# A change to a kernel

A Trainium2 kernel in Tile. Each change is traced through the code before it is run; then its result is given, and at the end why.

## The inputs

From the reference program:

~~~python
kernel_name = 'mk_conv_preact_d4_conv_nhwc128_35ac63'
~~~

The reference program's inputs, by name, type and shape:

~~~text
x: float32 [4, 56, 56, 128]
L0_conv_wq: float32 [128, 128]
L0_conv_bq: float32 [128]
L0_conv_wk: float32 [128, 128]
L0_conv_bk: float32 [128]
L0_conv_wv: float32 [128, 128]
L0_conv_bv: float32 [128]
L0_conv_wo: float32 [128, 128]
L0_conv_bo: float32 [128]
L0_conv_w1: float32 [128, 512]
L0_conv_b1: float32 [512]
L0_conv_w2: float32 [512, 128]
L0_conv_b2: float32 [128]
L0_conv_g1: float32 [128]
L0_conv_be1: float32 [128]
L0_conv_g2: float32 [128]
L0_conv_be2: float32 [128]
L1_conv_We: float32 [128, 256]
L1_conv_be: float32 [128]
L1_conv_Wn: float32 [128, 256]
L1_conv_bn: float32 [128]
L2_conv_wK: float32 [2, 1, 32, 16, 16, 2]
L2_conv_wKs: float32 [32, 1]
L2_conv_bKs: float32 [32]
L2_conv_wQ: float32 [2, 1, 32, 16, 16, 2]
L2_conv_wQs: float32 [32, 1]
L2_conv_bQs: float32 [32]
L2_conv_wV: float32 [2, 1, 32, 16, 16, 2]
L2_conv_wVs: float32 [32, 1]
L2_conv_bVs: float32 [32]
L2_conv_wP: float32 [2, 32, 1, 32, 32, 2]
L2_conv_wPs: float32 [1, 32]
L2_conv_bPs: float32 [1]
L2_conv_wM0: float32 [2, 1, 1, 32, 32, 2]
L2_conv_wM0s: float32 [1, 1]
L2_conv_bM0s: float32 [1]
L2_conv_wM1: float32 [2, 1, 1, 32, 32, 2]
L2_conv_wM1s: float32 [1, 1]
L2_conv_bM1s: float32 [1]
L2_conv_norm_g: float32 [6]
L2_conv_norm_b: float32 [6]
L3_conv_W: float32 [128, 128, 3, 1]
L3_conv_b: float32 [128]
~~~

## The kernel

This version passes the check below. Parts that the changes do not touch are left out, as marked.

~~~python
import functools
import math
from contextlib import ExitStack
import numpy as np
import concourse.bacc as bacc
import concourse.bass as bass
import concourse.tile as tile
from concourse import mybir
from concourse.bass_utils import run_bass_kernel_spmd
F32 = mybir.dt.float32
AF = mybir.ActivationFunctionType
ALU = mybir.AluOpType
AX = mybir.AxisListType
PSUM = bass.MemoryType.PSUM
DRAM = bass.MemoryType.DRAM
P = 128
B = 4
HH = 56
TOK = HH * HH
NB = 448
NBLK = TOK // NB
# ... lines 22 to 26 left out
def bc(ap, axis, n):
    ap = ap.unsqueeze(axis)
    shape = list(ap.shape)
    shape[axis] = n
    return ap.to_broadcast(shape)
# ... lines 32 to 71 left out
def load_pack(k, pool, name, pack, owners):
    ap, places = pack
    t = pool.tile(list(ap.shape), F32, name="t_" + name)
    k.nc.sync.dma_start(t, ap)
    for n, shape, c in places:
        v = t[:shape[0], c:c + math.prod(shape[1:])]
        if len(shape) > 2:
            dims = ["d%d" % i for i in range(1, len(shape))]
            v = v.rearrange("p (%s) -> p %s" % (" ".join(dims), " ".join(dims)), **dict(zip(dims, shape[1:])))
        for prefix, owner in owners:
            if n.startswith(prefix):
                setattr(owner, n[len(prefix):], v)
def make_consts(k, pool):
# ... lines 85 to 87 left out
    k.ones = pool.tile([P, P], F32, name="c_ones")
# ... lines 89 to 97 left out
def l0_host(i):
# ... lines 99 to 104 left out
    for n in "qk":
        wt = np.zeros((P, 2, P), f)
# ... lines 107 to 129 left out
def group_norm_stats(k, pool, psum, xt, tag):
# ... lines 131 to 136 left out
    ps = psum.tile([P, 512], F32, tag="mm", name="gn_ps")
    nc.tensor.matmul(ps[:, 0:1], k.g4, mv[:, 0:1], start=True, stop=True)
    mr = pool.tile([P, 2], F32, tag=tag + "mr", name="gn_mr")
# ... lines 140 to 151 left out
def layer_norm(k, pool, psum, src, dst, g, be):
    nc = k.nc
    for j0 in range(0, NBLK, 4):
# ... lines 155 to 157 left out
        for q, j in enumerate(js):
# ... lines 159 to 161 left out
            sq = pool.tile([P, NB], F32, tag="sq", name="ln_sq", bufs=2)
# ... lines 163 to 174 left out
        k.nc.scalar.activation(out, ps, AF.Identity, bias=bias)
# ... lines 176 to 182 left out
def window_attention(k, w, xw, xf):
    nc, tc = k.nc, k.tc
    scale = 1.0 / math.sqrt(32.0)
    with ExitStack() as es:
        big = es.enter_context(tc.tile_pool(name="w_big", bufs=1))
        wk = es.enter_context(tc.tile_pool(name="w_wk", bufs=2))
        ps_s = es.enter_context(tc.tile_pool(name="w_ps_s", bufs=1, space=PSUM))
        psum = es.enter_context(tc.tile_pool(name="w_ps", bufs=2, space=PSUM))
        mr = group_norm_stats(k, wk, psum, xw, "g")
# ... lines 192 to 248 left out
def fast_windows(k, w, xw, xf, mr, beside, Q, K, V, h1, inverse):
    nc, tc = k.nc, k.tc
    scale = 1.0 / math.sqrt(32.0)
    heads = [slice(32 * h, 32 * h + 32) for h in range(4)]
    halves = [slice(0, 64), slice(64, P)]
    N = 8 * WIN
# ... lines 255 to 258 left out
    with ExitStack() as es:
        big = es.enter_context(tc.tile_pool(name="w_big", bufs=1))
        wk = es.enter_context(tc.tile_pool(name="w_wk", bufs=2))
        psum = es.enter_context(tc.tile_pool(name="w_ps", bufs=2, space=PSUM))
# ... lines 263 to 279 left out
        outs, columns, squares, roots, chunk = {}, {}, {}, {}, 0
# ... lines 281 to 311 left out
        def score(g):
# ... lines 313 to 320 left out
            nc.scalar.activation(pT[:, :16 * WIN].rearrange("p (a n) -> p a n", a=2), ss[:, :, :8 * WIN], AF.Exp,
                                 scale=scale, bias=k.wkeys)
        def value(g):
            xg, kT, qd, vd, pT = fixed[g % BUFS]
            o = wk.tile([P, 2, 2, 4, 32], F32, name="w_o", bufs=3)
            for a in range(2):
# ... lines 327 to 335 left out
                nc.vector.tensor_mul(o[:, a].rearrange("p b h d -> p h b d"), po[:, :, :, 0:32], bc(rec, 3, 32))
            outs[g] = o
        def turn(g):
            o = outs.pop(g)
# ... lines 340 to 349 left out
        def output(g):
            pf = bank()
            nc.tensor.matmul(pf[:, :N], w.wo, columns.pop(g).rearrange("p a q b t -> p (a q b t)"), start=True, stop=True)
            evac(k, 1 if late else g, xf[:, g * N:(g + 1) * N], pf[:, :N], w.bvo)
        def central(g):
            pc = bank()
            nc.tensor.matmul(pc[:, :N], k.centre, xf[:, group(g)], start=True, stop=True)
            squares[g] = wk.tile([P, N], F32, name="w_sq")
            nc.scalar.activation(squares[g], pc[:, :N], AF.Square)
            copy(k, late, h1[:, group(g)], pc[:, :N])
        def variance(g):
# ... lines 361 to 364 left out
            nc.tensor.matmul(var[32 * q:32 * q + 32, :N], k.ones_c[:, 0:32], squares.pop(g), start=True, stop=True)
        def root(i):
            nc.scalar.activation(inverse[:, i, :], roots[i][:, :N], AF.Sqrt, scale=1024.0, bias=eps)
# ... lines 368 to 370 left out
        def divide(g):
            q = g % HALF
            pr = bank()
            rows = slice(32 * q, 32 * q + 32)
            nc.tensor.matmul(pr[:, :N], k.ones[rows, :], inverse[rows, g // HALF, :], start=True, stop=True)
            nc.vector.tensor_mul(h1[:, group(g)], h1[:, group(g)], pr[:, :N])
        def attended(g):
            nonlocal chunk
            b = group(g)
            for dst, wt, bias in ((Q, w.fq, w.fbq), (K, w.fk, w.fbk)):
                pm = bank()
                nc.tensor.matmul(pm[:, :N], wt, h1[:, b], start=True, stop=True)
                nc.scalar.activation(dst[:, b], pm[:, :N], AF.Identity, bias=bias)
            while chunk < 25 and (g == NG - 1 or chunk * P + 4 * P <= b.stop):
                pm = bank()
                m = min(4, 25 - chunk)
                for i in range(m):
                    c = chunk + i
                    for o in halves if c == 24 else (slice(0, P),):
                        nc.tensor.matmul(pm[o, i * P:(i + 1) * P], h1[:, c * P:min(c * P + P, TOK)], w.fv,
# ... lines 391 to 393 left out
        steps = beside(bank)
        root_next = False
        def step(root):
            nonlocal root_next
            if root or not root_next:
                root_next = next(steps, None) == "root"
# ... lines 400 to 416 left out
        while not root_next and next(steps, "end") not in ("root", "end"):
            pass
# ... lines 419 to 422 left out
        for _ in steps:
            pass
# ... lines 425 to 428 left out
    def use(banks):
        source.append(banks)
        return finish, len(rest)
    return use
def global_attention(k, w, xf):
    nc, tc = k.nc, k.tc
    scale = 1.0 / math.sqrt(32.0)
    with ExitStack() as es:
        big = es.enter_context(tc.tile_pool(name="a_big", bufs=1))
        wk = es.enter_context(tc.tile_pool(name="a_wk", bufs=3))
        psum = es.enter_context(tc.tile_pool(name="a_ps", bufs=2, space=PSUM))
        h1 = big.tile([P, TOK], F32, tag="h1", name="a_h1")
        layer_norm(k, wk, psum, xf, h1, w.g1, w.be1)
        qa = big.tile([P, 2, 2, TOK], F32, name="a_qa")
        ka = big.tile([P, 2, TOK], F32, name="a_ka")
        for i in range(2):
            nc.gpsimd.memset(qa[64 - 64 * i:128 - 64 * i, :, i, :], 0.0)
        for j in range(NBLK):
            for p in range(2):
# ... lines 448 to 452 left out
                for i in range(2):
                    o = slice(64 * i, 64 * i + 64)
# ... lines 455 to 463 left out
        oT = big.tile([P, TOK], F32, tag="h1", name="a_oT")
        mx7 = big.tile([KC, NKC, 2, NBLK], F32, name="a_mx7")
        for p in range(2):
            rows = slice(0, 97)
            for c in range(NKC):
                cs = slice(c * KC, (c + 1) * KC)
                for j in range(NBLK):
                    for i in range(2):
                        pm = psum.tile([P, 512], F32, tag="mm", name="a_p1")
                        nc.tensor.matmul(pm[:KC, :NB], qa[rows, p, i, cs], ka[rows, p, blk(j)], start=True, stop=True)
                        nc.vector.tensor_reduce(mx7[:, c, i, j:j + 1], pm[:KC, :NB], AX.X, ALU.max)
            mx = wk.tile([KC, NKC, 2], F32, name="a_mx")
            nc.vector.tensor_reduce(mx, mx7, AX.X, ALU.max)
            for j in range(NBLK):
# ... lines 478 to 484 left out
            for j in range(NBLK):
                po = psum.tile([P, 512], F32, tag="acc", name="a_po")
                for c in range(NKC):
                    cs = slice(c * KC, (c + 1) * KC)
# ... lines 489 to 492 left out
                    nc.scalar.activation(pT, ss[:, :, :NB], AF.Exp, scale=scale)
# ... lines 494 to 497 left out
                for i in range(2):
                    d = slice(64 * i + 32, 64 * i + 64)
                    nc.vector.reciprocal(rec[d], po[d, :NB])
                    o = slice(64 * p + 32 * i, 64 * p + 32 * i + 32)
                    nc.vector.tensor_mul(oT[o, blk(j)], po[64 * i:64 * i + 32, :NB], rec[d])
                    nc.scalar.activation(oT[o, blk(j)], oT[o, blk(j)], AF.Identity, bias=w.bv[o])
        for j in range(NBLK):
# ... lines 505 to 510 left out
WHOLE = slice(0, NB)
# ... lines 512 to 514 left out
def fast_layer(k, w, xw, xf, x1, st, beside, mr):
    nc, tc = k.nc, k.tc
    scale = 1.0 / math.sqrt(32.0)
    heads = [slice(32 * h, 32 * h + 32) for h in range(4)]
    half = (slice(0, 64), slice(64, 128))
    with ExitStack() as es:
        big = es.enter_context(tc.tile_pool(name="f_big", bufs=1))
        qT = big.tile([P, TOK], F32, name="f_qT")
        kT = big.tile([P, TOK], F32, name="f_kT")
        va = big.tile([P, 25, P], F32, name="f_va")
        oT = big.tile([P, TOK], F32, name="f_oT")
        inverse = big.tile([P, 2, 8 * WIN], F32, name="f_inverse")
        use = fast_windows(k, w, xw, xf, mr, beside, qT, kT, va, oT, inverse)
        ring = es.enter_context(tc.tile_pool(name="f_ring", bufs=1)).tile([P, RING, NB], F32, name="f_ring")
        wk = es.enter_context(tc.tile_pool(name="f_wk", bufs=2))
        pm = es.enter_context(tc.tile_pool(name="f_ps", bufs=1, space=PSUM)).tile([P, 8, 512], F32, name="f_pm")
# ... lines 531 to 533 left out
        blocks = [Env() for _ in range(NBLK)]
        queue, ready = [], []
        def by_ones(j):
            return LAST_ONES if j == NBLK - 1 else BY_ONES
# ... lines 538 to 564 left out
        def value(j, c, part):
            e = blocks[j]
            e.po = pm[:, 7, :]
            for h in range(4):
                o = half[h % 2] if c == 24 else slice(0, P)
# ... lines 570 to 575 left out
        def values(room):
            while ready and room > 0:
                j, c, part = ready.pop(0)
                if room == 1 and part == WHOLE:
                    part = slice(0, NB // 2)
                    ready.insert(0, (j, c, slice(NB // 2, NB)))
# ... lines 582 to 584 left out
        def remainder(j):
            ss = bank(0)
            for h in range(4):
                nc.tensor.matmul(ss[half[h % 2], h // 2, :NB], kT[heads[h], 24 * P:TOK], qT[heads[h], blk(j)],
                                 start=True, stop=True)
            blocks[j].p24 = wk.tile([P, 2, NB], F32, name="f_p24")
            nc.scalar.activation(blocks[j].p24, ss[:, 0:2, :NB], AF.Exp, scale=scale)
        def finish(j, left=None):
            e = blocks[j]
            pd = bank(j < NBLK - 1)
            for n, p in enumerate([e.acc] + [slots(j, c) for c in by_ones(j)]):
                for h in range(4):
                    nc.tensor.matmul(pd[heads[h], 0, :NB], k.ones[:, 0:32], p[:, h, :], start=(n == 0), stop=False)
# ... lines 598 to 600 left out
            for h in range(4):
                o = half[h % 2]
                nc.tensor.matmul(pd[heads[h], 0, :NB], k.ones[o, 0:32], e.p24[o, h // 2, :], start=False, stop=True)
# ... lines 604 to 612 left out
            if j == NBLK - 1:
# ... lines 614 to 617 left out
        def centre(i, n):
            pc = pm[:, n, :NB]
            nc.tensor.matmul(pc, k.centre, xf[:, blk(i)], start=True, stop=True)
            nc.scalar.activation(qT[:, blk(i)], pc, AF.Square)
            nc.scalar.copy(oT[:, blk(i)], pc)
        def deviation(i0, m, n):
# ... lines 624 to 627 left out
            nc.scalar.activation(r, pm[:32 * m, n, :NB], AF.Sqrt, scale=1024.0, bias=eps[:32 * m])
            nc.vector.reciprocal(r, r)
        def divide(i0, m, n):
            for q in range(m):
                rows = slice(32 * q, 32 * q + 32)
                nc.tensor.matmul(pm[:, n + q, :NB], k.ones[rows, :], kT[rows, blk(i0)], start=True, stop=True)
# ... lines 634 to 636 left out
        N = 8 * WIN
        parts = [slice(wi * N, (wi + 1) * N) for wi in range(8)]
        made = {}
        def hidden(wi):
            hT = made[wi] = ring[:, 4 * (wi % 2):4 * (wi % 2) + 4, :N]
            for f in range(4):
                nc.tensor.matmul(pm[:, f, :N], w.f1[:, f * P:(f + 1) * P], oT[:, parts[wi]], start=True, stop=True)
                nc.scalar.activation(hT[:, f, :], pm[:, f, :N], AF.Gelu, bias=w.fb1[:, f:f + 1])
# ... lines 645 to 652 left out
        def result(wi):
            ts, hT = parts[wi], made.pop(wi)
# ... lines 655 to 673 left out
        with tc.manual_schedule(engines={mybir.EngineType.PE, mybir.EngineType.Activation, mybir.EngineType.DVE}):
            t, special, n_bank = 0, 0, 0
            def scores(n):
# ... lines 677 to 685 left out
                nc.scalar.activation(ring[:, slot:slot + m, :], ss[:, :m, :NB], AF.Exp, scale=scale)
                for q in range(t // 4, (t + m) // 4):
                    queue.append((*divmod(q, 24), WHOLE))
# ... lines 689 to 702 left out
            while t < 96 * NBLK:
# ... lines 704 to 709 left out
                if special < NBLK and t >= 96 * special + 7 and (not special or hasattr(blocks[special - 1], "raw")):
# ... lines 711 to 715 left out
                    if not j:
                        ready.append((0, 24, WHOLE))
                    else:
                        started = hasattr(blocks[j], "po")
                        finish(j - 1, j if started else None)
                        if not started:
                            ready.append((j, 24, WHOLE))
            last = NBLK - 1
# ... lines 724 to 726 left out
                values(4)
            copied = finish(last)
            divide(0, 4, 4)
            copied()
            centre(4, 2)
            hidden(0)
            hidden(1)
            result(0)
            nc.tensor.matmul(pm[:, 5, :NB], w.wo, oT[:, blk(last)], start=True, stop=True)
            output(last, pm[:, 5, :NB])
            centre(5, 6)
            hidden(2)
            centre(6, 7)
            result(1)
            deviation(4, 3, 5)
            hidden(3)
            result(2)
            divide(4, 3, 5)
            for wi in range(3, 8):
                if wi < 7:
                    hidden(wi + 1)
                result(wi)
# ... lines 749 to 756 stand in the diff
        for f in range(4):
# ... lines 758 to 765 stand in the diff
            setattr(w, n, f)
        w.fb1 = pool.tile([P, 4], F32, name="w_fb1")
        nc.vector.tensor_add(w.fb1, ps[:, 4:8], w.b1)
# ... lines 769 to 774 stand in the diff
    for j in range(NBLK):
        nc.vector.bn_stats(st[:, j, :], x[:, blk(j)])
        yield
    mv = wk.tile([P, 2], F32, name="i_mv")
    nc.vector.bn_aggr(mv, st.rearrange("p a b -> p (a b)"))
    ps = psum.tile([P, 512], F32, tag="mm", name="i_ps")
    nc.tensor.matmul(ps[:, 0:1], k.g4, mv[:, 0:1], start=True, stop=True)
    yield
    mr = k.mr[:, b, :]
    t = wk.tile([P, 2], F32, name="i_t")
    nc.vector.tensor_copy(mr[:, 0:1], ps[:, 0:1])
    nc.vector.tensor_sub(t[:, 0:1], mv[:, 0:1], mr[:, 0:1])
    nc.vector.scalar_tensor_tensor(t[:, 0:1], t[:, 0:1], t[:, 0:1], mv[:, 1:2], ALU.mult, ALU.add)
    nc.tensor.matmul(ps[:, 1:2], k.g4, t[:, 0:1], start=True, stop=True)
    nc.scalar.activation(t[:, 1:2], ps[:, 1:2], AF.Sqrt, bias=k.eps)
    yield
# ... lines 791 to 807 stand in the diff
            q = n % 4
            if q == 0:
# ... lines 810 to 848 stand in the diff
            nc.tensor.matmul(ps[:, layer, i, 1, :], bias, k.ident, start=not layer, stop=True)
    yield
# ... lines 851 to 857 stand in the diff
        norm = wk.tile([1, 2, 2, 4], F32, name="z_norm%d" % layer, bufs=1)
        both, limit = bounds[layer]
        nc.vector.tensor_reduce(norm, both.rearrange("p i a (h d) -> p i a h d", h=4), AX.X, ALU.add)
        bounds[layer] = norm, limit
    yield
def scores_are_small(k, bounds, pool, wk):
    nc = k.nc
    most = wk.tile([1, 2, 4], F32, name="z_most", bufs=1)
    for layer, (norm, limit) in enumerate(bounds):
        if not layer:
            nc.vector.tensor_scalar_mul(norm[:, :, 0, :], norm[:, :, 0, :], k.longest)
        nc.scalar.activation(norm, norm, AF.Sqrt)
        nc.vector.tensor_add(norm[:, :, 0, :], norm[:, :, 0, :], norm[:, :, 1, :])
        nc.vector.scalar_tensor_tensor(most[:, layer, :], norm[:, 0, 0, :], 1.0 / limit, norm[:, 1, 0, :],
                                       ALU.mult, ALU.mult)
    top = wk.tile([1, 1], F32, name="z_top1", bufs=1)
    nc.vector.tensor_reduce(top, most.rearrange("p a h -> p (a h)"), AX.X, ALU.max)
    k.small = pool.tile([1, 1], mybir.dt.int32, name="z_small")
    nc.vector.tensor_scalar(k.small, top, math.sqrt(32.0), None, ALU.is_lt)
    return nc.values_load(k.small[0:1, 0:1], min_val=0, max_val=1)
def mlp(k, w, xf, xw, x1, st):
    nc, tc = k.nc, k.tc
    N = 8 * WIN
    with ExitStack() as es:
        big = es.enter_context(tc.tile_pool(name="m_big", bufs=1))
        wk = es.enter_context(tc.tile_pool(name="m_wk", bufs=2))
        psum = es.enter_context(tc.tile_pool(name="m_ps", bufs=2, space=PSUM))
        y = big.tile([P, TOK], F32, name="m_y")
        parts = [slice(wi * N, (wi + 1) * N) for wi in range(8)]
        def hidden(ts):
            hT = wk.tile([P, 4, N], F32, name="m_hT")
            for f in range(4):
                ph = psum.tile([P, 512], F32, tag="mm", name="m_ph", bufs=4)
                nc.tensor.matmul(ph[:, :N], w.f1[:, f * P:(f + 1) * P], y[:, ts], start=True, stop=True)
                nc.scalar.activation(hT[:, f, :], ph[:, :N], AF.Gelu, bias=w.fb1[:, f:f + 1])
# ... lines 893 to 895 left out
        squares, roots = {}, {}
        root = wk.tile([P, 1], F32, name="m_root")
        nc.scalar.activation(root, k.eps, AF.Sqrt)
        def central(wi):
# ... lines 900 to 902 left out
            squares[wi] = wk.tile([P, N], F32, name="m_sq", bufs=3)
            if wi < 4:
                nc.scalar.activation(squares[wi], pc[:, :N], AF.Square)
                nc.vector.tensor_copy(yb, pc[:, :N])
            else:
                nc.scalar.copy(yb, pc[:, :N])
                nc.gpsimd.tensor_mul(squares[wi], yb, yb)
        def deviation(wi):
            pv = psum.tile([P, 512], F32, tag="v", name="m_pv")
            nc.tensor.matmul(pv[:, :N], k.ones_c, squares.pop(wi), start=True, stop=True)
            roots[wi] = wk.tile([P, N], F32, name="m_r", bufs=8)
            nc.scalar.activation(roots[wi], pv[:, :N], AF.Sqrt, bias=k.eps)
        def divide(wi):
            if wi < 8:
                r = roots.pop(wi)
# ... lines 918 to 938 left out
        ahead = hidden(parts[0])
        for wi, ts in enumerate(parts):
            hT = ahead
            if wi < 7:
                ahead = hidden(parts[wi + 1])
# ... lines 944 to 965 left out
def edge_layer(k, w, x1, st):
# ... lines 967 to 969 left out
    quarters = [slice(32 * q, 32 * q + 32) for q in range(4)]
    with ExitStack() as es:
        big = es.enter_context(tc.tile_pool(name="e_big", bufs=1))
        wk = es.enter_context(tc.tile_pool(name="e_wk", bufs=2))
        psum = es.enter_context(tc.tile_pool(name="e_ps", bufs=1, space=PSUM))
        def bank():
            return psum.tile([P, 512], F32, tag="mm", name="e_mm")
        xg = big.tile([P, TOK], F32, name="e_xg")
        shift = wk.tile([P, 1], F32, name="e_shift", bufs=1)
        ready = {}
        def normed(j):
            if j < 2:
                apply_norm(k, xg[:, blk(j)], xf[:, blk(j)], mr)
            elif j < NBLK:
                nc.scalar.activation(xg[:, blk(j)], xf[:, blk(j)], AF.Identity, bias=shift, scale=mr[:, 1:2])
        def project(j):
            if j >= NBLK:
# ... lines 987 to 989 left out
            def first(r):
                nc.tensor.matmul(pa[r][:, :NB], w.W1[:, r, :], xg[:, blk(j)], start=True, stop=True)
            first(0)
# ... lines 993 to 997 left out
            for r in range(1, 4):
                first(r)
# ... lines 1000 to 1002 left out
        def evacuate(j, part):
            if j >= NBLK:
                return
            pc, pa, c, a = ready[j]
            for r in range(2 * part, 2 * part + 2):
                nc.scalar.activation(a[:, r, :], pa[r][:, :NB], AF.Identity, bias=w.be[:, r:r + 1])
                if r == 0:
                    nc.scalar.copy(c.rearrange("p r l m -> p (r l m)"), pc[:, :NB])
            if part == 1:
                nc.scalar.activation(xf[:, blk(j)], xf[:, blk(j)], AF.Identity, bias=w.bn)
        def terms(j, m, t, r0, r1, e):
            pc, _, c, a = ready[j]
            if e == "d":
                c = pc[:, :NB].rearrange("p (r l m) -> p r l m", r=4, l=8)
            cm = bc(c[:, r0:r1, :, m], 3, HH)
# ... lines 1018 to 1038 left out
        with tc.manual_schedule(engines={mybir.EngineType.PE, mybir.EngineType.Activation, mybir.EngineType.DVE}):
            idle = psum.tile([P, 512], F32, tag="e_pc", name="e_idle", bufs=2)
            def fill(n):
                for _ in range(n):
                    nc.tensor.matmul(idle[:, :3 * P], k.ident, bc(k.ones, 1, 3), start=True, stop=True)
            mr = group_norm_factors(k, wk, bank, st, fill)
            nc.vector.tensor_scalar(shift, mr[:, 0:1], mr[:, 1:2], -1.0, ALU.mult, ALU.mult)
# ... lines 1046 to 1052 left out
            for j in range(NBLK):
                end = j == NBLK - 1
# ... lines 1055 to 1059 left out
                for e in turns:
                    ms.append(at[e])
# ... lines 1062 to 1069 left out
                for g, e in enumerate(turns):
# ... lines 1071 to 1096 left out
                    if g == 11:
                        for r in range(4):
                            nc.tensor.matmul(acc[quarters[r], :NB].rearrange("p (l n) -> p l n", l=8), w.S[:, 1, :],
                                             bc(rest[:, r, :], 2, HH), start=False, stop=False)
                        if end:
                            po = begun(j)
                    if g == 8:
                        if ns:
                            nc.vector.tensor_reduce(rest[:, 0:2], ready[j][2][:, 0:2, :, 0:nd + 1], AX.X, ALU.add)
                        nc.vector.tensor_reduce(rest[:, 2 if ns else 0:4], ready[j][2][:, 2 if ns else 0:4, :, 0:nd], AX.X, ALU.add)
# ... lines 1107 to 1112 left out
            finish(NBLK - 1, output(*last, po))
def edge_weights(k, w, pool):
    for n, t in (("nW2", w.W2), ("nbn", w.bn)):
        r = pool.tile(list(t.shape), F32, name="e_" + n)
        k.nc.vector.tensor_scalar_mul(r, t, -1.0)
        setattr(w, n, r)
# ... lines 1119 to 1134 left out
def l2_constants():
# ... lines 1136 to 1140 left out
    def fh(freqs, scale):
# ... lines 1142 to 1145 left out
        return np.stack([np.stack(x, 1), np.stack(ix, 1)], 1) * scale
# ... lines 1147 to 1255 left out
def normed_images(k, w, st, b, wk, bank, xp, xad, xat):
    nc = k.nc
    def tiny(name):
        return wk.tile([P, HH], F32, name="s_" + name, bufs=1)
# ... lines 1260 to 1268 left out
    ps = bank()
    nc.tensor.matmul(ps[:, 0:1], k.g4, mv[:, 0:1], start=True, stop=True)
    yield
    mr = wk.tile([P, 2], F32, name="s_mr", bufs=1)
    t1 = wk.tile([P, 1], F32, name="s_t1", bufs=1)
    nc.vector.tensor_copy(mr[:, 0:1], ps[:, 0:1])
    nc.vector.tensor_sub(t1, mv[:, 0:1], mr[:, 0:1])
    nc.vector.scalar_tensor_tensor(t1, t1, t1, mv[:, 1:2], ALU.mult, ALU.add)
    yield
    ps = bank()
# ... lines 1279 to 1283 left out
    mean, sq, d = tiny("mean"), tiny("sq"), tiny("d")
# ... lines 1285 to 1292 left out
    nc.scalar.activation(t1, var, AF.Sqrt, bias=k.eps)
# ... lines 1294 to 1300 left out
    ps = bank()
# ... lines 1302 to 1309 left out
    ps = bank()
# ... lines 1311 to 1321 left out
    nc.scalar.activation(d, d, AF.Sqrt, bias=k.eps)
# ... lines 1323 to 1329 left out
    wk, psum = pools
# ... lines 1331 to 1333 left out
        ps = psum.tile([P, 512], F32, tag="row", name="s_pr")
# ... lines 1335 to 1344 left out
    wk, psum = pools
    o = slice(64 * (b % 2), 64 * (b % 2) + 64)
    for c0, c1, v in C_BLOCKS_S:
        ps = psum.tile([P, 512], F32, tag="acc", bufs=4, name="s_ps")
# ... lines 1349 to 1358 left out
        ps = psum.tile([P, 512], F32, tag="acc", bufs=4, name="s_pr2")
# ... lines 1360 to 1369 left out
        ps = psum.tile([P, 512], F32, tag="acc", bufs=4, name="s_px")
# ... lines 1371 to 1375 left out
def spectra(k, w, st, xat, images):
# ... lines 1377 to 1380 left out
    with ExitStack() as es:
        wk = es.enter_context(tc.tile_pool(name="s_wk", bufs=2))
        psum = es.enter_context(tc.tile_pool(name="s_ps", bufs=3, space=PSUM))
        tiny = es.enter_context(tc.tile_pool(name="s_pt", bufs=1, space=PSUM))
# ... lines 1385 to 1388 left out
        first = [first_transform(k, st, b, (wk, psum), st.x1 if b == B - 1 else images(b), zs) for b in range(B)]
        idle = tiny.tile([P, 512], F32, name="s_pt")
        def fill(n):
            for _ in range(n):
                nc.tensor.matmul(idle[:, :3 * P], k.ident, bc(k.ones, 1, 3), start=True, stop=True)
# ... lines 1394 to 1466 left out
def attention_weights(k, I, w, st):
    nc, tc = k.nc, k.tc
    g, g4 = st.g, st.g4
    with ExitStack() as es:
        big = es.enter_context(tc.tile_pool(name="q_big", bufs=1))
        wk = es.enter_context(tc.tile_pool(name="q_wk", bufs=2))
        psum = es.enter_context(tc.tile_pool(name="q_ps", bufs=2, space=PSUM))
# ... lines 1474 to 1494 left out
        def make(bp, c, n, b2):
# ... lines 1496 to 1499 left out
            if b2 is not None:
                if not odd:
                    odd.append(psum.tile([P, 2, B, HH], F32, tag="p", name="q_odd", bufs=1))
# ... lines 1503 to 1510 left out
        def product(bp, c, n, b2):
            u = made.pop((bp, c, n, b2))
            first, last = (c, n) == (0, 0), (c, n) == (15, 1)
# ... lines 1514 to 1536 left out
        def softmax(bp, bank, less, scale, ends=((0, 1),)):
# ... lines 1538 to 1561 left out
        between = [skips(0), skips(1)]
        ahead = 4
        for item in seq[:ahead]:
            make(*item)
        for n, item in enumerate(seq):
# ... lines 1567 to 1569 left out
            if item[1:3] == (15, 1):
                for i in range(2):
                    collect(item[0], i)
                if item[0] == 0:
                    make(1, 1, 0, None)
                    make(1, 1, 1, None)
                    between.append(softmax(0, lambda: psum.tile([P, 4, P], F32, tag="t", name="q_pt", bufs=1),
# ... lines 1577 to 1579 left out
        for steps in between:
# ... lines 1581 to 1583 left out
def attend(k, I, w, st, dd, xat, xm, softmax, beside, psum):
    nc, tc = k.nc, k.tc
    with ExitStack() as es:
        mk = es.enter_context(tc.tile_pool(name="x_wk", bufs=1))
        wk = es.enter_context(tc.tile_pool(name="u_wk", bufs=2))
# ... lines 1589 to 1626 left out
        first = (((0, 1, "p"), (1, 2, "d"), (5, 2, "p"), (3, 2, "d"), (7, 1, "d")),
                 ((0, 2, "d"), (2, 2, "d"), (6, 2, "p"), (4, 2, "d")))
        steps = {(0, 11): (softmax,), (0, 9): (softmax,), (0, 8): (softmax,), (0, 6): (softmax,), (0, 4): (softmax,),
# ... lines 1630 to 1674 left out
def mix_images(k, I, w, st, wk, bank, xat, xm):
# ... lines 1676 to 1679 left out
    def load(u):
        if u < len(parts):
            bp, w0 = parts[u]
# ... lines 1683 to 1728 left out
    for u, (bp, w0) in enumerate(parts):
# ... lines 1730 to 1747 left out
        nc.scalar.activation(out, x, AF.Identity, scale=f)
    def plus(out, x, y):
        nc.scalar.activation(out, x, AF.Identity, bias=y)
# ... lines 1751 to 1786 left out
    def add(self, engine, cost, run, after=(), takes=(), gives=(), lag=0.0, table=None):
        op = Env()
        op.engine, op.cost, op.run, op.after, op.lag, op.table = engine, cost, run, list(after), lag, table
# ... lines 1790 to 1809 left out
def half_sample(k, w, st, plan, b, half, whole, pools, rows, x2d, xm):
    nc = k.nc
    wk, bank, banks = pools.wk, pools.bank, pools.banks
# ... lines 1813 to 1821 left out
        return wk.tile(shape, F32, tag=tag, name="o_" + tag, bufs=plan.buffers.get(tag, 6))
    def slots(x, i):
        return x.rearrange("p (g s) h -> p s g h", s=4)[:, 2 * i:2 * i + 2]
    def op(engine, cost, after=(), takes=(), gives=(), **kw):
# ... lines 1826 to 1856 left out
    def over_w(src, after, gives=()):
# ... lines 1858 to 1870 left out
    def weighted(m, after, z, y, dc=None):
# ... lines 1872 to 1913 left out
    def root(name, src, after, bias):
        @op("ACT", 0.3, after, table="sqrt")
        def run():
            nc.scalar.activation(V[name], V[src], AF.Sqrt, bias=bias)
# ... lines 1918 to 1936 left out
    def scaled(pv, f, gain, after, d, y):
        @op("DVE", 1.2, after, (), [d, y])
        def run():
            for gs, p in by_group(V[pv]):
                nc.vector.scalar_tensor_tensor(V.v[:, gs], p, gain, bc(V[f][:, gs], 2, 112), ALU.mult, ALU.mult)
        return run
    def squares(src, after, sq):
        ops = []
        for i in range(2):
            def run(i=i):
                if i == 0:
                    V.sq = tile_of([P, T, HH], "sq")
                nc.scalar.activation(slots(V.sq, i), slots(V[src], i), AF.Square)
            ops.append(plan.add("ACT", 0.86, run, [after[i]] + ops, [sq] if i == 0 else []))
# ... lines 1951 to 1970 left out
    for i in range(2):
        def add(i=i):
            nc.vector.tensor_add(slots(V.att[:, :, :HH], i), slots(V.a, i), V.c[i])
        adds.append(plan.add("DVE", 0.97, add, [c, clear, load_a], (), [ds[i]]))
    sq = buf("sq")
    V.att_ = None
    def squares_of_att(i):
        if i == 0:
            V.sq = tile_of([P, T, HH], "sq")
        nc.scalar.activation(slots(V.sq, i), slots(V.att[:, :, :HH], i), AF.Square)
    sqs = []
    for i in range(2):
        sqs.append(plan.add("ACT", 0.86, lambda i=i: squares_of_att(i), [adds[i]] + sqs, [sq] if i == 0 else []))
    w1, z1, z = over_w("att", adds)
    var = sums("s1", k.ones_px, "sq", HH, sqs, [sq])
# ... lines 1986 to 1988 left out
    def roots():
        V.r = tile_of([P, 2, G], "r")
        nc.scalar.activation(V.r[:, 0], V.s1, AF.Sqrt, bias=k.eps)
        nc.scalar.activation(V.r[:, 1], V.s1, AF.Sqrt, bias=w.eps2, scale=w.c1)
# ... lines 1993 to 1998 left out
    var = sums("f", k.ones[:112], "t1", 32, [square], [t1])
# ... lines 2000 to 2004 left out
    def skip():
        nc.gpsimd.tensor_mul(V.a, V.att[:, :, :HH], bc(V.fs, 2, HH))
# ... lines 2007 to 2012 left out
    for i in range(2):
        def add2(i=i):
            nc.vector.tensor_add(slots(V.a, i), slots(V.a, i), V.c[i])
        adds2.append(plan.add("DVE", 0.97, add2, [c, skip], (), [ds[i]]))
    clear = padded("g", tg, [inv])
    gelus = []
    for i in range(2):
        def gelu(i=i):
            nc.scalar.activation(slots(V.g[:, :, :HH], i), slots(V.a, i), AF.Gelu, bias=w.bg)
        gelus.append(plan.add("ACT", 0.95, gelu, [adds2[i], clear] + gelus, table="gelu"))
# ... lines 2023 to 2037 left out
    def constant():
        nc.scalar.activation(xh(), xh(), AF.Identity, bias=w.bo)
    @op("POOL", 2.8, [skip, w1] + sqs)
    def normed():
        nc.gpsimd.tensor_mul(V.att[:, :, :HH], V.att[:, :, :HH], bc(V.f1, 2, HH))
# ... lines 2043 to 2048 left out
    var = sums("q", k.ones[:112], "t1", 32, [square], [t1])
# ... lines 2050 to 2064 left out
    def less_mean():
        nc.gpsimd.tensor_add(V.v[:, :, :HH], V.v[:, :, :HH], bc(V.dcs, 2, HH))
# ... lines 2067 to 2069 left out
    for i in range(2):
# ... lines 2071 to 2074 left out
        adds3.append(plan.add("DVE", 1.24, add3, [c, w2], (), [ds[i]] + ([tg] if i else [])))
    sq = buf("sq")
    sqs = squares("a", adds3, sq)
    var = sums("r5", k.ones_px, "sq", HH, sqs, [sq])
# ... lines 2079 to 2084 left out
    for i in range(2):
        def last(i=i):
            ts = slice(14 * i, 14 * i + 14)
            nc.gpsimd.tensor_mul(V.a[:, ts], V.a[:, ts], bc(V.f5[:, ts], 2, HH))
# ... lines 2089 to 2095 left out
        whole.done.append(plan.add("DVE", 1.1, stats, [p]))
    @op("DVE", 1.77, whole.done[-2:])
    def sums_a():
        nc.vector.tensor_reduce(whole.nl[:, t0:t0 + T], xh(), AX.X, ALU.add)
    @op("DVE", 3.0, whole.done[-2:])
    def sums_l():
        nc.vector.tensor_reduce(whole.na[:, half], xh().rearrange("p l a -> p a l"), AX.X, ALU.add)
    whole.sums = (whole.sums if half else []) + [sums_a, sums_l]
def last_layer(k, w, plan, b, whole, pools, out):
    nc = k.nc
    wk, bank, banks = pools.wk, pools.bank, pools.banks
# ... lines 2107 to 2112 left out
        return wk.tile(shape, F32, tag=tag, name="o_" + tag, bufs=plan.buffers.get(tag, 2))
    def op(engine, cost, after=(), takes=(), gives=(), **kw):
# ... lines 2115 to 2124 left out
        V.ps = bank()
# ... lines 2126 to 2138 left out
    def root():
        nc.scalar.activation(V.r, V.pv[:, 0:1], AF.Sqrt, bias=k.eps)
    @op("DVE", 1.0, [root])
    def scale():
# ... lines 2143 to 2153 left out
    @op("DVE", 1.2, [scale, over_l], (), [b3])
# ... lines 2155 to 2169 left out
        V.ps = ps = bank()
# ... lines 2171 to 2180 left out
    for i, (j, n) in enumerate(pieces):
        d, o = buf("d"), buf("o")
        def spread(i=i, j=j, n=n):
            V["o%d" % i] = x = tile_of([P, 16, HH], "o")[:, :n]
            nc.gpsimd.tensor_add(x, bc(V.s12[:, 0, j:j + n], 2, HH), bc(V.s12[:, 1, :], 1, n))
        def convolve(i=i, j=j, n=n):
            V["d%d" % i] = pd = banks()
# ... lines 2188 to 2201 left out
        p2 = plan.add("PE", 0.3 * n, convolve, [scale] + whole.done, [d])
        whole.convolve.append(p2)
# ... lines 2204 to 2206 left out
def attended_rows(k, st, plan, bp, pools):
# ... lines 2208 to 2210 left out
    rows.y, rows.ops, first = {}, [], []
    rows.of = {}
    units = [(2 * bp + b2, half) for b2 in range(2) for half in range(2)]
    for c0 in range(0, 32, 8):
# ... lines 2215 to 2217 left out
        def turn(c0=c0, L=L):
# ... lines 2219 to 2221 left out
            L.pt = pools.banks().rearrange("p i (c t) -> p (i c) t", c=4)
            for c in range(8):
                nc.tensor.transpose(L.pt[:112, c, :], st.y[:, bp, c0 + c].rearrange("p i r -> p (i r)"), k.ident)
        p = plan.add("PE", 1.8, turn, first, [d] + ([("y0", u) for u in units] if c0 == 0 else []))
        first = first or [p]
        for b, half in units:
# ... lines 2228 to 2231 left out
            rows.ops.append(plan.add("DVE" if dve else "ACT", 0.4, copy_rows, [p], (), [d]))
            rows.of.setdefault((b, half), []).append(rows.ops[-1])
# ... lines 2234 to 2265 left out
def outputs(k, w, st, ys, x2d, xm, out, psum):
    tc = k.tc
    with ExitStack() as es:
        pools = Env()
        pools.wk = es.enter_context(tc.tile_pool(name="o_wk", bufs=2))
# ... lines 2271 to 2273 left out
        def banks():
# ... lines 2275 to 2277 left out
        pools.bank, pools.banks = bank, banks
        def x_pool():
            if not opened:
                ys.close()
                opened.append(es.enter_context(tc.tile_pool(name="o_x", bufs=3, side="right")))
# ... lines 2283 to 2286 left out
        plan = Plan(a=4, t=5, y0=4, y=3, z=2, t0=2, t1=2, v=3, sq=1, x=3, o=3, b=2, d=3)
# ... lines 2288 to 2290 left out
        wholes = [Env() for _ in range(B)]
# ... lines 2292 to 2295 left out
        for b, op in ((1, wholes[3].spread[0]), (2, wholes[3].factors)):
            for p in wholes[b].convolve:
                p.after.append(op)
        plan.issue([int(n) for n in OUTPUT_ORDER.split()])
def group_norm_factors(k, pool, bank, st, fill):
# ... lines 2301 to 2303 left out
    ps = bank()
    fill(2)
    nc.tensor.matmul(ps[:, 0:1], k.g4, mv[:, 0:1], start=True, stop=True)
    fill(1)
    mr = pool.tile([P, 2], F32, tag="mr", name="gf_mr")
    nc.vector.tensor_copy(mr[:, 0:1], ps[:, 0:1])
    t = pool.tile([P, 1], F32, tag="gt", name="gf_t")
    nc.vector.tensor_sub(t, mv[:, 0:1], mr[:, 0:1])
    nc.vector.tensor_mul(t, t, t)
    nc.vector.tensor_add(t, t, mv[:, 1:2])
    ps = bank()
    nc.tensor.matmul(ps[:, 0:1], k.g4, t, start=True, stop=True)
    fill(1)
    nc.scalar.activation(t, ps[:, 0:1], AF.Sqrt, bias=k.eps)
    nc.vector.reciprocal(mr[:, 1:2], t)
    return mr
def l3_host(i):
    return {"w3_W": i["L3_conv_W"][:, :, :, 0].transpose(1, 2, 0), "w3_b": i["L3_conv_b"].reshape(P, 1)}
def build(k, packs, I, out):
    nc, tc = k.nc, k.tc
    with ExitStack() as es:
        cp = es.enter_context(tc.tile_pool(name="const", bufs=1))
        dp = es.enter_context(tc.tile_pool(name="dram", bufs=1, space=DRAM))
        x2d = dp.tile([B, P, HH, HH], F32, name="x2d")
        xad = dp.tile([B - 1, P, HH, HH], F32, name="xad")
        xat = dp.tile([B, HH, P, HH], F32, name="xat")
        xm = dp.tile([B, HH, P, HH], F32, name="xm")
        x1s = ExitStack()
        x1p = x1s.enter_context(tc.tile_pool(name="x1p", bufs=1, side="right"))
        x1w = x1p.tile([P, HH + 1, HH], F32, name="x1")
        x1 = x1w[:, :HH, :]
        dd = dp.tile([3, 4, 2, 16, NB], F32, name="dd")
        l2p = es.enter_context(tc.tile_pool(name="l2", bufs=1))
        st = Env()
        st.x1 = x1w
        st.norm = l2p.tile([P, B, 2, HH], F32, name="norm")
        with tc.tile_pool(name="w01", bufs=1) as wp, tc.tile_pool(name="io", bufs=1) as io:
            xw = io.tile([P, TOK], F32, name="xw")
            with ExitStack() as pre:
                xs = pre.enter_context(tc.tile_pool(name="i_x", bufs=B - 1))
                x = [xw] + [xs.tile([P, TOK], F32, name="i_x") for _ in range(B - 1)]
# ... lines 2345 to 2355 stand in the diff
                wk = pre.enter_context(tc.tile_pool(name="i_wk", bufs=2))
                psum = pre.enter_context(tc.tile_pool(name="i_ps", bufs=2, space=PSUM))
# ... lines 2358 to 2369 stand in the diff
                    nc.sync.dma_start(xw, x)
                xf = io.tile([P, TOK], F32, name="xf")
                st = io.tile([P, 9, 6], F32, name="x1_st")
                front(k, w0, xw, xf, x1, st)
                edge_layer(k, w1, x1, st)
                if to is not None:
                    nc.sync.dma_start(to, x1)
            def norms(b, bank):
                if b < 0:
                    return iter(())
                return normed_images(k, w2, st, b, io, bank, x1w, xad, xat)
            with tc.If(small_scores > 0) as small:
                for b in range(B):
                    first_layers(lambda *a: fast_layer(*a, functools.partial(norms, b - 1), k.mr[:, b, :]), I["x"][b],
                                 x2d[b] if b < B - 1 else None, loaded=b == 0)
            with small.Else():
                with tc.For_i(0, B, 1) as b:
                    first_layers(general_layer,
                                 I["x"][bass.ds(b, 1)].rearrange("b p t -> (b p) t"),
                                 x2d[bass.ds(b, 1)].rearrange("b p l n -> (b p) l n"))
                with tc.tile_pool(name="n_x", bufs=2) as xs, tc.tile_pool(name="n_ps", bufs=2, space=PSUM) as psum:
                    for b in range(B - 1):
                        xp = xs.tile([P, HH, HH], F32, name="n_x")
                        nc.sync.dma_start(xp, x2d[b])
                        for _ in normed_images(k, w2, st, b, io, lambda: psum.tile([P, 512], F32, name="n_ps"), xp,
                                               xad, xat):
                            pass
        x2s = ExitStack()
        x2p = x2s.enter_context(tc.tile_pool(name="x2", bufs=2, side="right"))
        def images(b):
            if b not in loaded:
                xp = loaded[b] = x2p.tile([P, HH + 1, HH], F32, name="s_x2")
                for o in (slice(0, 29), slice(29, HH)):
# ... lines 2403 to 2408 left out
        nc.sync.dma_start(x2d[B - 1], x1)
# ... lines 2410 to 2413 left out
        st.dc = l3p.tile([1, B, HH], F32, name="dc")
        with tc.tile_pool(name="xh", bufs=1) as xp:
            st.xh = xp.tile([112, B, 2, 32, HH], F32, name="xh")
            with tc.tile_pool(name="sp", bufs=1) as sp:
# ... lines 2418 to 2420 left out
                st.apart = dp.tile([8, 16, B, 64], F32, name="apart")
                with tc.tile_pool(name="g_wk", bufs=1, side="right") as wk:
# ... lines 2423 to 2432 left out
                st.AT = st.atp.tile([112, 16, B, 64], F32, name="AT")
                last_softmax = attention_weights(k, I, w2, st)
            psum = es.enter_context(tc.tile_pool(name="l2_ps", bufs=2, space=PSUM))
            attend(k, I, w2, st, dd, xat, xm, last_softmax, conv_weights(k, w2, l2p), psum)
            ats.close()
        w2.slot = es.enter_context(tc.tile_pool(name="slot", bufs=1)).tile([P, 4, P], F32, name="slot")
        nc.vector.tensor_copy(w2.slot, bc(k.ident[:, 0::32], 2, P))
        outputs(k, w2, st, ys, x2d, xm, out, psum)
def kernel(**inputs):
# ... lines 2442 to 2450 left out
    out = nc.dram_tensor("out", (B, P, HH, HH), F32, kind="ExternalOutput").ap()
# ... lines 2452 to 2458 left out
~~~

## The check

Each version is built for the chip and then run in the instruction-level simulator with its race detector on. The run must end, and the outputs must be finite and agree with the reference within bounds. A version can fail by a data race, a semaphore race, a deadlock, NaN or inf, wrong values, a read of memory that it has not written, or a refusal by the build. The simulator fills memory that was never written with NaN and refuses most reads of bytes that still belong to an earlier tile. Tile gives a tile its slot at its first write; tiles of one tag take their slots in the order in which the code first writes them, while other ready work may be reordered; a deadlock over slots is found when the kernel is built.

## Change 1, to the kernel above

~~~diff
--- before.py
+++ after.py
@@ -749,8 +749,9 @@
             statistics(7)
 def attention_bias(k, w, pool):
     nc = k.nc
-    with k.tc.tile_pool(name="b_ps", bufs=1, space=PSUM) as psum:
-        ps = psum.tile([P, 512], F32, name="b_p")
+    psum = k.tc.tile_pool(name="b_ps", bufs=1, space=PSUM)
+    ps = psum.__enter__().tile([P, 512], F32, name="b_p")
+    if True:
         nc.tensor.matmul(ps[:, 0:1], w.wo, w.bv, start=True, stop=True)
         for i, t in enumerate((w.wq, w.wk, w.wv)):
             nc.tensor.matmul(ps[:, 1 + i:2 + i], t, w.be1, start=True, stop=True)
@@ -758,8 +759,9 @@
             nc.tensor.matmul(ps[:, 4 + f:5 + f], w.w1[:, f * P:(f + 1) * P], w.be2, start=True, stop=True)
         for n, t, g in (("fq", w.wq, w.g1), ("fk", w.wk, w.g1), ("fv", w.wv, w.g1), ("f1", w.w1, w.g2)):
             f = pool.tile(list(t.shape), F32, name="w_" + n)
-            nc.vector.tensor_scalar_mul(f, t, g)
+            nc.gpsimd.tensor_scalar_mul(f, t, g)
             setattr(w, n, f)
+    def added():
         for i, (n, bias) in enumerate((("bvo", w.bo), ("fbq", w.bq), ("fbk", w.bk), ("fbv", w.bv))):
             f = pool.tile([P, 1], F32, name="w_" + n)
             nc.vector.tensor_add(f, ps[:, i:i + 1], bias)
@@ -769,6 +771,8 @@
         nc.tensor.matmul(ps[:, 8:9], w.wo, w.fbv, start=True, stop=True)
         w.fbvo = pool.tile([P, 1], F32, name="w_fbvo")
         nc.vector.tensor_add(w.fbvo, ps[:, 8:9], w.bo)
+        psum.__exit__(None, None, None)
+    return added
 def norm_steps(k, x, b, wk, psum):
     nc = k.nc
     st = wk.tile([P, NBLK, 6], F32, name="i_st")
@@ -791,17 +795,18 @@
     nc.vector.reciprocal(mr[:, 1:2], t[:, 1:2])
     nc.vector.scalar_tensor_tensor(t[:, 0:1], mr[:, 0:1], -1.0, mr[:, 1:2], ALU.mult, ALU.mult)
     sq = wk.tile([P, TOK], F32, name="i_sq")
-    nc.scalar.activation(sq, x, AF.Square, bias=t[:, 0:1], scale=mr[:, 1:2])
+    for o in (slice(0, 4 * NB), slice(4 * NB, TOK)):
+        nc.scalar.activation(sq[:, o], x[:, o], AF.Square, bias=t[:, 0:1], scale=mr[:, 1:2])
     k.squares[b] = sq
     yield
-def input_norms(k, x, pool, wk, psum, between):
+def input_norms(k, x, pool, wk, psum, weights):
     nc = k.nc
     k.mr = pool.tile([P, B, 2], F32, name="mr0")
     k.longest = pool.tile([1, 1], F32, name="longest")
     k.squares = {}
     tops = wk.tile([P, NBLK], F32, name="i_tops", bufs=1)
     banks = {}
-    def measure(b):
+    def products(b):
         sq = k.squares.pop(b)
         for j in range(NBLK):
             n = NBLK * b + j
@@ -810,39 +815,66 @@
                 banks[n // 4] = psum.tile([P, 512], F32, tag="i_len", name="i_len", bufs=3)
             nc.tensor.matmul(banks[n // 4][32 * q:32 * q + 32, :NB], k.ones[:, 0:32], sq[:, blk(j)],
                              start=True, stop=True)
-            if q == 3:
-                nc.vector.tensor_reduce(tops[:, n // 4:n // 4 + 1], banks.pop(n // 4)[:, :NB], AX.X, ALU.max)
+    def longest(b):
+        for n in range(NBLK * b // 4, (NBLK * b + NBLK) // 4):
+            nc.vector.tensor_reduce(tops[:, n:n + 1], banks.pop(n)[:, :NB], AX.X, ALU.max)
+    ps = psum.tile([1, 2, 2, 2, P], F32, tag="z_p", name="z_p", bufs=1)
+    def fill(n):
+        for _ in range(n):
+            nc.tensor.matmul(ps[:, 0].rearrange("p i a c -> p (i a c)")[:, :3 * P], k.ones[:, 0:1], bc(k.ones, 1, 3),
+                             start=True, stop=True)
     steps = [norm_steps(k, x[b], b, wk, psum) for b in range(B)]
+    work = weights(ps)
     for _ in range(NBLK + 1):
         next(steps[0])
-    for b in range(B):
-        ahead = steps[b + 1] if b + 1 < B else iter(())
+    for b in range(1, B):
         for n in range(NBLK + 1):
-            next(ahead, None)
+            next(steps[b])
             if n in (1, 4):
-                next(steps[b])
-        next(between, None)
-        if b:
-            measure(b - 1)
-    for _ in between:
-        pass
-    measure(B - 1)
+                next(steps[b - 1])
+            if n == 5 and b > 1:
+                fill(3)
+                products(b - 2)
+            if n == 5 and b == 3:
+                next(work)
+        if b == 2:
+            longest(0)
+    longest(1)
+    fill(2)
+    next(steps[3])
+    next(steps[3])
+    products(2)
+    longest(2)
+    next(work)
+    next(work)
+    products(3)
+    next(work)
+    next(work)
+    longest(3)
     top = wk.tile([P, 1], F32, name="i_top", bufs=1)
     nc.vector.tensor_reduce(top, tops, AX.X, ALU.max)
+    fill(2)
     pt = psum.tile([P, 512], F32, tag="i_len", name="i_pt", bufs=3)
     nc.tensor.matmul(pt[0:1, :P], top, k.ident, start=True, stop=True)
+    fill(4)
+    next(work)
     nc.vector.tensor_reduce(k.longest, pt[0:1, :P], AX.X, ALU.max)
-def score_bounds(k, w, bounds, wk, psum, limits=(76.0, 64.0)):
+def score_bounds(k, w, bounds, wk, ps, limits=(76.0, 64.0)):
     nc = k.nc
-    ps = psum.tile([1, 2, 2, 2, P], F32, tag="z_p", name="z_p", bufs=1)
+    squares = []
+    for layer in range(2):
+        for wt in (w.wq, w.wk):
+            sq = wk.tile([P, P], F32, name="z_sq", bufs=4)
+            if layer:
+                nc.gpsimd.tensor_scalar_mul(sq, wt, w.g1)
+                nc.gpsimd.tensor_mul(sq, sq, sq)
+            else:
+                nc.gpsimd.tensor_mul(sq, wt, wt)
+            squares.append(sq)
+    yield
     for layer in range(2):
         for i, (wt, bias) in enumerate(((w.wq, w.bq), (w.wk, w.bk))):
-            sq = wk.tile([P, P], F32, name="z_sq", bufs=4)
-            if layer:
-                nc.vector.tensor_scalar_mul(sq, wt, w.g1)
-                nc.vector.tensor_mul(sq, sq, sq)
-            else:
-                nc.vector.tensor_mul(sq, wt, wt)
+            sq = squares.pop(0)
             nc.tensor.matmul(ps[:, layer, i, 0, :], k.ones[:, 0:1], sq, start=True, stop=True)
             if layer:
                 nc.tensor.matmul(ps[:, layer, i, 1, :], w.be1, wt, start=True, stop=False)
@@ -851,7 +883,8 @@
     for layer in range(2):
         both = wk.tile([1, 2, 2, P], F32, name="z_both")
         nc.vector.tensor_scalar_mul(both[:, :, 0, :], ps[:, layer, :, 0, :], float(P) if layer else 1.0)
-        nc.scalar.activation(both[:, :, 1, :], ps[:, layer, :, 1, :], AF.Square)
+        nc.vector.tensor_copy(both[:, :, 1, :], ps[:, layer, :, 1, :])
+        nc.gpsimd.tensor_mul(both[:, :, 1, :], both[:, :, 1, :], both[:, :, 1, :])
         bounds.append((both, limits[layer]))
     yield
     for layer in range(2):
@@ -2345,11 +2378,10 @@
                 w0, w1, w2 = Env(), Env(), Env()
                 owners = (("const_", k), ("in_w0_", w0), ("in_w1_", w1), ("in_w2_", w2))
                 for b in range(B):
-                    if b == 3:
-                        load_pack(k, wp, "first", packs["first"], owners)
                     nc.sync.dma_start(x[b], I["x"][b])
                     if b == 0:
                         load_pack(k, cp, "shared", packs["shared"], owners)
+                load_pack(k, wp, "first", packs["first"], owners)
                 load_pack(k, wp, "edge", packs["edge"], owners)
                 load_pack(k, l2p, "images", packs["images"], owners)
                 make_consts(k, cp)
@@ -2358,12 +2390,14 @@
                 pre.enter_context(tc.manual_schedule(engines={mybir.EngineType.PE, mybir.EngineType.Activation,
                                                               mybir.EngineType.DVE}))
                 bounds = []
-                def between():
+                def weights(ps):
+                    yield from score_bounds(k, w0, bounds, wk, ps)
+                    added = attention_bias(k, w0, wp)
+                    edge_weights(k, w1, wp)
                     yield
-                    yield from score_bounds(k, w0, bounds, wk, psum)
-                    attention_bias(k, w0, wp)
-                    edge_weights(k, w1, wp)
-                input_norms(k, x, wp, wk, psum, between())
+                    added()
+                    yield
+                input_norms(k, x, wp, wk, psum, weights)
                 small_scores = scores_are_small(k, bounds, wp, wk)
             def first_layers(front, x, to, loaded=False):
                 if not loaded:
~~~

### Trace

1. The hunks in order.
 - `attention_bias`: the `b_ps` pool is entered by hand. The four weight products (`fq`, `fk`, `fv`, `f1`) move to `nc.gpsimd.tensor_scalar_mul`. The additions, the `ps[:, 8:9]` matmul and `psum.__exit__` move into a returned closure `added`.
 - `norm_steps`: the Square over `i_sq` becomes two column slices, [0,1792) and [1792,3136).
 - `input_norms`: `measure` is split into `products` (PE, tag `i_len`) and `longest` (DVE, into `tops`). `z_p` is made here, `fill` writes into it, and the loop drives `steps` and a generator `work`.
 - `score_bounds`: takes `ps`, builds four `z_sq` tiles on GpSimd before a new yield, and replaces a ScalarE Square by a DVE copy and a GpSimd multiply.
 - `build`: the `first` pack loads after all images, and `weights` replaces `between`.

2. Generator counts. `norm_steps` yields 7 times in its `bn_stats` loop, then after the first `g4` matmul (8), after the Sqrt (9) and after the Square (10). The opening loop takes 8 from `steps[0]`. In trip b, n=0..7 takes 8 from `steps[b]`, while n=1 and n=4 take the 9th and 10th from `steps[b - 1]`. So `k.squares[0]` is set at b=1 n=4, `[1]` at b=2 n=4, `[2]` at b=3 n=4. `next(steps[3])` twice afterwards sets `[3]`. The pops come at b=2 n=5 (0), b=3 n=5 (1), then `products(2)` and `products(3)` after the loop. Every key exists before its pop.

3. Does `work` run out or stop short? Its yields are: after the squares (1), after the score matmuls (2), after `both` (3), after `norm` (4), after `edge_weights` (5), after `added()` (6). The calls are one at b=3, two after `longest(2)`, two after `products(3)`, one after `fill(4)`: six. `next` therefore never raises StopIteration, and `added()` has run before `scores_are_small`.

4. `i_len` indices, NBLK=7, keyed by n//4.
 - products(0), n=0..6: banks 0, 1. longest(0): range(0,1) reduces 0.
 - products(1), n=7..13: fills bank 1's q=3, then makes 2, 3. longest(1): range(1,3) reduces 1, 2.
 - products(2), n=14..20: completes 3, makes 4, 5. longest(2): range(3,5).
 - products(3), n=21..27: completes 5, makes 6. longest(3): range(5,7).
 
 `tops` columns 0..6 are all written, each from a bank whose four quarters have been written. No partly written bank is read.

5. Can three `i_len` slots deadlock under the manual order of PE, ACT and DVE? At b=3, banks 1, 2, 3 are live together; bank 0 went at `longest(0)`, placed at the end of trip 2. In `products(2)` banks 3, 4, 5 are live, with 1 and 2 reduced before it. In `products(3)` 5 and 6 are live, and `i_pt` comes after both are reduced. The count never passes 3, and every releasing reduce precedes the reuse in program order.

6. `i_sq` has two slots. The third tile is first written at b=3 n=4, after `products(0)` read the first at b=2 n=5. The fourth comes after `products(1)`. `i_ps` (tag `mm`, two slots) holds block b's statistics from its 8th step to the 9th in the next trip, so two suffice; `i_t` lives from the 9th to the 10th. No cycle.

7. PSUM space: `mm` 2 banks, `i_len` 3, `z_p` 2*2*2*128*4 = 4096 bytes, 2 banks; `b_ps` 1. The sum is 8, the 2 MiB buffer's eight banks per partition. `b_ps` is still the innermost PSUM pool when `added` exits it, and no new `i_ps` tag appears while it is open. The printed `edge_weights` opens no PSUM pool; its possible continuation is among lines left out.

8. Does `fill` spoil the score sums? It writes `ps[:, 0]` flattened to 512 columns, cut to 384: all in the first 2 KiB bank. Its operands are `k.ones[:, 0:1]` (M=1) and a [128,3,128] broadcast, so the output [1,384] matches; `k.ones` comes from `make_consts`, called earlier. The fills before yield 2 are overwritten by layer 0's matmuls. Layer 0's readers are the DVE scale and copy at yield 3; `fill(2)` and `fill(4)` come after them in program order, with Tile tracking the write after the read. Layer 1 occupies the other bank.

9. Accumulation bits. The Trainium skill's PSUM page says a `first_mm` matmul clears bits over the whole bank of its quadrants while leaving data. In layer 1 the only open pair is `w.be1` with start=True followed directly by `bias` with start=False on the same columns. PE matmuls complete in program order, and no fill or other start falls between the two. The sum holds. In `b_ps`, columns 0..8 are single closed matmuls, and column 8's clear leaves columns 0..7 in place.

10. GpSimd operands: `wt`, `w.g1`, `sq`, `both` and `f` are all SBUF; the PSUM reads in the `both` step stay on VectorE, which fits the skill's rule that GpSimd cannot touch PSUM. `tensor_scalar_mul` with a [P,1] scalar is elementwise; the Trainium skill does not say it is refused on GpSimd. Could one core read another's partitions stale in `tensor_mul(sq, sq, sq)`? Each partition reads only itself, so the same core wrote it, and Tile orders the pair besides.

11. `z_sq` has bufs=4 and four tiles are made before any matmul consumes one: slots exactly suffice, and `squares.pop(0)` hands them over in the same layer and q/k order. `z_both` needs two slots for two layers and `wk` has bufs=2. The copied half is squared in place before `tensor_reduce` reads it; same values as the Square.

12. `added` as a closure: `f`, `i`, `n` and `bias` are its own locals; `ps`, `psum`, `pool`, `w` and `nc` are captured. The column-8 matmul reads `w.fbv`, written earlier within it. `w.fq` and the rest come from GpSimd and are read only by later layers, tracked by tile. The pack order matters only for time: every reader of `w0` is traced after its load. The split Square covers 1792 + 1344 = 3136 columns, so no column of `sq` stays unwritten.

13. Weighing: no definite fault was found. The riskiest new access is `fill` into the live `z_p` bank; it closes because `nc.vector.tensor_copy(both[:, :, 1, :], ps[:, layer, :, 1, :])` and the scale before it precede the later fills. The remaining doubts are the builder's acceptance of the hand-entered pool and of the GpSimd scalar multiply. The forecast is a pass.

Verdict before the run: it passes the check (chance of passing: 86 in 100).

### Result

The version passed the check. It also gave the right result on a Trainium2 chip.

## Why change 1 passed

A near version read memory that it had not written, or went out of bounds:

~~~text
RuntimeError: Attempt to read data for sbuf tensor i_tops_120 (id: 24) accessed memory that's partially uninitialized
~~~

From that version to this one:

~~~diff
--- before.py
+++ after.py
@@ -817,5 +817,5 @@
                              start=True, stop=True)
     def longest(b):
-        for n in range((NBLK * b + 3) // 4, (NBLK * b + NBLK) // 4):
+        for n in range(NBLK * b // 4, (NBLK * b + NBLK) // 4):
             nc.vector.tensor_reduce(tops[:, n:n + 1], banks.pop(n)[:, :NB], AX.X, ALU.max)
     ps = psum.tile([1, 2, 2, 2, P], F32, tag="z_p", name="z_p", bufs=1)
~~~

The place that could most easily have broken is the split of `measure`. In the version before the change, each reduce sat beside its matmuls under `if q == 3:`, so every group of four quarters filled its column of `tops`. The change moves the reduces into `longest(b)`, which must recompute which groups are due.

The line that keeps it right is `for n in range(NBLK * b // 4, (NBLK * b + NBLK) // 4):`. With `NBLK` 7 the ranges are 0; 1, 2; 3, 4; 5, 6. Each end meets the next start, so all seven columns are written before `nc.vector.tensor_reduce(top, tops, AX.X, ALU.max)`. A group that straddles two blocks is reduced by the later one, whose `products` call completes it first.

The near version started at `(NBLK * b + 3) // 4`, which rounds up: 0, 2, 4, 6, with the same ends 1, 3, 5, 7. Groups 1, 3 and 5 fell between two ranges, so three columns of `tops` were never written. The message names `i_tops_120` as partially uninitialized; the reader is likely the reduce into `top`, since the message names no instruction. The rule comes from the check: a version can fail by a read of memory that it has not written, and here the simulator refused such a read. The passing version also gave the right result on a chip.

The trace in hindsight. Step 4 decided it: it ran `longest` for all four blocks, got banks 0; 1, 2; 3, 4; 5, 6, and concluded that columns 0..6 of `tops` are all written. That is exactly the coverage the near version lost.

Recounted: 10 yields per `norm_steps`, six calls of `work`, at most three live `i_len` banks, 2 + 3 + 2 + 1 = 8 PSUM banks, and 1792 + 1344 = 3136 columns.

The doubts left open in step 13, the hand-entered pool and the scalar multiply on GpSimd, are settled by the pass. Step 7 set aside a possible continuation of `edge_weights` among the lines left out. Step 13 named `fill` in `z_p` as the riskiest access; no near version that breaks it is shown.

To carry over. When a reduce is moved out of the loop that fills its groups and the group size does not divide the block length, list the index ranges of every call and check that each start equals the previous end, so that no column of the result stays unwritten.
